# A change to a kernel

A Trainium2 kernel in raw Bass. Each change is traced through the code before it is run; then its result is given, and at the end why.

## The inputs

From the reference program:

~~~python
kernel_name = 'mk_perceiver_d2_seqx_r8_4ee57b'
~~~

The reference program's inputs, by name, type and shape:

~~~text
x: float32 [16, 64, 256]
ctx_512: float32 [16, 128, 64]
L0_xattn_Wq: float32 [2048, 256]
L0_xattn_w_kc_q: float32 [16, 128, 192]
L0_xattn_w_kc_kv: float32 [16, 128, 64]
L0_xattn_W_qr: float32 [16, 192, 64]
L0_xattn_W_kr: float32 [16, 64, 64]
L0_xattn_Wo: float32 [256, 2048]
L0_attn_c_attn_w: float32 [256, 768]
L0_attn_c_attn_b: float32 [768]
L0_attn_c_proj_w: float32 [256, 256]
L0_attn_c_proj_b: float32 [256]
L0_attn_cam_gate: float32 [128]
L0_attn_cam_w0: float32 [1]
L0_attn_cam_w1: float32 [1]
L0_ffn_w_gate: float32 [1024, 256]
L0_ffn_w_up: float32 [1024, 256]
L0_ffn_w_down: float32 [256, 1024]
L0_ffn_ln_weight: float32 [1024]
L1_xattn_Wq: float32 [2048, 256]
L1_xattn_w_kc_q: float32 [16, 128, 192]
L1_xattn_w_kc_kv: float32 [16, 128, 64]
L1_xattn_W_qr: float32 [16, 192, 64]
L1_xattn_W_kr: float32 [16, 64, 64]
L1_xattn_Wo: float32 [256, 2048]
L1_attn_W_Q: float32 [16, 256, 128]
L1_attn_b_Q: float32 [16, 128]
L1_attn_W_K: float32 [16, 256, 128]
L1_attn_b_K: float32 [16, 128]
L1_attn_W_V: float32 [16, 256, 128]
L1_attn_b_V: float32 [16, 128]
L1_attn_W_O: float32 [16, 128, 256]
L1_attn_b_O: float32 [256]
L1_ffn_w_gating: float32 [2, 256, 1024]
L1_ffn_w_linear: float32 [1024, 256]
~~~

## The kernel

This version passes the check below. Parts that the changes do not touch are left out, as marked.

~~~python
from contextlib import ExitStack
import numpy as np
import concourse.bass as bass
from concourse import mybir
ALU = mybir.AluOpType
ACT = mybir.ActivationFunctionType
AX = mybir.AxisListType
F32 = mybir.dt.float32
F16 = mybir.dt.float16
BF16 = mybir.dt.bfloat16
F8 = mybir.dt.float8e4
P = 128
B, S, D = 16, 64, 256
# ... lines 14 to 16 left out
TILES = B * S // P
CC = D // P
TH = TILES // 2
# ... lines 20 to 31 left out
def wait(eng, sem, value):
    if isinstance(value, int) and value <= 0:
        return
    eng.wait_ge(sem, value)
def settle(eng, n, passed):
    if not isinstance(n, int):
        eng.sem_inc(passed)
def accumulate(nc, out, factors):
    last = len(factors) - 1
    for n, (lhs, rhs) in enumerate(factors):
        mm = nc.tensor.matmul(out, lhs, rhs, start=(n == 0), stop=(n == last))
    return mm
def split_factors(hi, lo, other_hi, other_lo):
    return [(hi, other_hi), (hi, other_lo), (lo, other_hi)]
def normalise_steps(nc, g, tag, first_bank=6, store=None):
# ... lines 47 to 51 left out
    TWOS = TILES // 2
    def statistics(dve, q):
# ... lines 54 to 62 left out
        nc.vector.tensor_scalar(m.all_var[:, rows], m.all_moments[:, rows, 1], LN_EPS, None,
                                ALU.add).then_inc(moments_done, 1)
    def rstd(pool, q):
        pool.wait_ge(moments_done, q + 1)
        rows = slice(q * TH, (q + 1) * TH)
        nc.gpsimd.tensor_tensor(out=m.all_rstd[:, rows], in0=m.all_var[:, rows],
                                in1=m.minus_half[:].broadcast_to([P, TH]),
# ... lines 70 to 83 left out
    def high(act, k):
# ... lines 85 to 87 left out
        else:
            nc.scalar.activation(m.xt_hi[:, :, 2 * k:2 * k + 2, :], turn[k % 2], ACT.Copy).then_inc(hi_done, 1)
    def low(dve, k):
        dve.wait_ge(hi_done, k + 1)
        nc.vector.tensor_tensor(m.xt_lo[:, :, 2 * k:2 * k + 2, :], turn[k % 2],
                                m.xt_hi[:, :, 2 * k:2 * k + 2, :], ALU.subtract).then_inc(lo_done, 1)
# ... lines 94 to 117 left out
def rotate_keys_steps(nc, g, own):
# ... lines 119 to 127 left out
    def gpsimd(pool):
        hd = DC // 2
        cos = m.kcos[:].unsqueeze(1).broadcast_to([P, B, DC])
        sin = m.ksin[:].unsqueeze(1).broadcast_to([P, B, DC])
# ... lines 132 to 137 left out
        nc.gpsimd.tensor_tensor(out=m.kv2[:, :, 0, :], in0=m.kv2[:, :, 0, :], in1=crossed[:],
                                op=ALU.add).then_inc(rotated, 1)
# ... lines 140 to 163 left out
def pair_loop(eng, step):
    step(0, 0, 0, True)
    step(1, 1, 0, True)
    with eng.Fori(1, PAIRS // 2 - 1) as i:
# ... lines 168 to 191 left out
def prepare_attention_weights(nc, g, own):
    m, a = g.m, g.a
    raw = own.enter_context(nc.sbuf_tensor("raw_attn", [P, CC, 3 * D], F32))
    loaded, stepped = g.sem("attn_loaded"), g.sem("attn_stepped")
    def load(eng):
        eng.dma_start(raw[:], a["l0_attn_w"]).then_inc(loaded, 16)
        for dst, name in ((m.attn_proj, "l0_proj_w"), (m.qk_bias, "l0_qk_bias"), (m.cam_gate, "l0_gate_vec")):
            eng.dma_start(dst[:], a[name]).then_inc(g.l0_loaded, 16)
        for dst, name in ((m.v_bias, "l0_v_bias"), (m.proj_bias, "l0_proj_bias"), (m.cam_w0, "l0_w0"),
                          (m.cam_w1, "l0_w1"), (m.ln_weight, "l0_ln_weight")):
            n = dst.shape[1]
            eng.dma_start(dst[:], a[name].rearrange("(a n) -> a n", a=1).broadcast_to([P, n]))\
                .then_inc(g.l0_loaded, 16)
        eng.dma_start(m.mask[:], a["pair_mask"]).then_inc(g.l0_loaded, 16)
        eng.dma_start(m.ident_h[:], a["ident_h"]).then_inc(g.l0_loaded, 16)
    def split(pool):
        pool.wait_ge(loaded, 16)
        nc.gpsimd.tensor_scalar(m.attn_w_hi[:], raw[:], 1.0, 0.0, ALU.mult, ALU.add).then_inc(stepped, 1)
        pool.wait_ge(stepped, 1)
        nc.gpsimd.tensor_tensor(out=m.attn_w_lo[:], in0=raw[:], in1=m.attn_w_hi[:],
# ... lines 212 to 215 left out
def load_ffn_weights(nc, g, eng):
    for k, name in enumerate(("l0_gate", "l0_up", "l0_down")):
        eng.dma_start(g.m.raw_ffn[:, k, :], g.a[name]).then_inc(g.ffn_loaded, 16)
def ternary_weight_steps(nc, g, own):
# ... lines 220 to 229 left out
    def round_weights(pool):
# ... lines 231 to 238 left out
        after(nc.gpsimd.partition_all_reduce(size_all[:], size[:], P, bass.bass_isa.ReduceOp.add))
        after(nc.gpsimd.tensor_scalar(m.ffn_mean[:], size_all[:], 1.0 / (FFN * D), None, ALU.mult))
        after(nc.gpsimd.tensor_scalar(m.ffn_mean[:], m.ffn_mean[:], QUANT_EPS, None, ALU.max))
        after(nc.gpsimd.tensor_tensor(out=inverse[:], in0=m.ffn_mean[:], in1=minus_one[:], op=ALU.pow))
        for k in range(3):
            raw = m.raw_ffn[:, k, :]
            after(nc.gpsimd.tensor_scalar(raw, raw, inverse[:, k:k + 1], ROUND, ALU.mult, ALU.add))
            after(nc.gpsimd.tensor_scalar(raw, raw, -ROUND, 1.0, ALU.add, ALU.mult))
# ... lines 247 to 251 left out
def cross_project_plain(nc, g):
    m, a = g.m, g.a
    Q2 = DCQ // 2
    with ExitStack() as own:
        def sb(name, shape, dt):
            return own.enter_context(nc.sbuf_tensor(name, shape, dt))
# ... lines 258 to 295 left out
            def step(n, u, i, more):
                wait(sp, m_done, n - 1)
                wait(sp, o_done, n - 1)
                for dst, name in ((wqr, "l0_wqr"), (wkr, "l0_wkr"), (wkcq, "l0_wkcq"), (wq, "l0_wq"),
                                  (wkv, "l0_wkv"), (wo, "l0_wo")):
                    sp.dma_start(dst[u][:], a[name][n]).then_inc(loaded[u], 16)
                if isinstance(n, int) and n == 1:
                    keys.sync(sp)
                    prep.load(sp)
# ... lines 305 to 307 left out
        def _(pe):
# ... lines 309 to 322 left out
            def multiply_b(n, u):
                pe.wait_ge(a_kept, n + 1)
                wait(pe, b_kept, n)
                for h in range(2):
                    mm = accumulate(nc, bank_b[:, h, :],
# ... lines 328 to 338 left out
            def project(n, u, half):
                pe.wait_ge(m_lo, n + 1)
                wait(pe, lat.lo_done, 2 * (2 * n + half - 1))
                factors = []
                for c in range(CC):
                    xs = [x[:, c, half * TH:(half + 1) * TH, :] for x in (m.xt_hi, m.xt_lo)]
                    factors += split_factors(fold_hi[u][:, c, :], fold_lo[u][:, c, :], *xs)
                accumulate(nc, g.bank[4 + half][:], factors).then_inc(q_done, 1)
            def step(n, u, i, more):
                v = 1 - u
                if more:
                    multiply_a(n + 1, v, i + u)
                    multiply_o(n + 1, v)
                project(n, u, 0)
                if more:
                    multiply_b(n + 1, v)
                project(n, u, 1)
                if more:
                    multiply_m(n + 1, v)
# ... lines 358 to 387 left out
            def step(n, u, i, more):
                v = 1 - u
                if more:
                    keep_a(n + 1)
                    keep_o(n + 1)
                lat.high(act, n, u, 0)
                if more:
                    keep_b(n + 1)
                lat.high(act, n, u, 1)
                if more:
                    keep_m(n + 1, v)
# ... lines 399 to 411 left out
            def step(n, u, i, more):
                lat.low(dve, n, u, 0)
                lat.low(dve, n, u, 1)
                if more:
                    keep_m(n + 1, 1 - u)
# ... lines 417 to 421 left out
def cross_attention(nc, g, tag, load_ahead=None):
    m = g.m
    HP = PAIRS // 2
    with ExitStack() as own:
        def sb(name, shape, dt):
            return own.enter_context(nc.sbuf_tensor(f"{tag}_{name}", shape, dt))
# ... lines 428 to 434 left out
        scored, maxed, exped = g.sem(f"{tag}_scored"), g.sem(f"{tag}_maxed"), g.sem(f"{tag}_exped")
        inverted, normed = g.sem(f"{tag}_inverted"), g.sem(f"{tag}_normed")
        turned, turn_kept = g.sem(f"{tag}_turned"), g.sem(f"{tag}_turn_kept")
        keys_kept, mixed, mix_kept = g.sem(f"{tag}_keys"), g.sem(f"{tag}_mixed"), g.sem(f"{tag}_mix_kept")
        out_done, added = g.sem(f"{tag}_out"), g.sem(f"{tag}_added")
# ... lines 440 to 442 left out
        mix_bank, out_bank = g.bank[4][:], g.bank[5][:, 0:D]
# ... lines 444 to 448 left out
        def tile_loop(eng, step, after=lambda i: None):
            step(0, True, False, False)
            step(1, True, True, False)
            with eng.Fori(2, TILES) as i:
                step(i, True, True, True)
            after(TILES - 1)
            step(TILES, False, True, True)
            after(TILES)
            step(TILES + 1, False, False, True)
            after(TILES + 1)
        @block.tensor
        def _(pe):
            def step(i, head, middle, tail):
                for u in range(2):
# ... lines 463 to 471 left out
                    if tail and u == 0:
                        pe.wait_ge(mix_kept, 2 * i - 2)
                        wait(pe, added, i - 2)
                        accumulate(nc, out_bank,
                                   [(ctx_t[:, n, :, :].rearrange("p b s -> p (b s)"), m.out_mat[:, n, :])
                                    for n in range(PAIRS)]).then_inc(out_done, 1)
                    if head:
                        for q in range(2):
                            wait(pe, exped, 2 * j + q - 1)
                            for n in range(HP):
                                at = 2 * (q * HP + n)
                                lhs = m.q_stack[:, j, at:at + 2, :]
                                mm = accumulate(nc, score_bank[q][:, n, :],
                                                [(lhs, m.kvt_hi[:, j, :]), (lhs, m.kvt_lo[:, j, :])])
                            mm.then_inc(scored, 1)
                    if middle:
# ... lines 488 to 494 left out
                        mm.then_inc(mixed, 1)
# ... lines 496 to 498 left out
        def _(act):
            def step(i, head, middle, tail):
                for u in range(2):
                    j = 2 * i + u
                    if head:
                        for q in range(2):
                            act.wait_ge(maxed, 2 * j + q + 1)
                            wait(act, turned, 2 * j + q - 3)
                            for n in range(q * HP, (q + 1) * HP):
                                e = nc.scalar.activation(probs[u][:, n, :], score_bank[q][:, n - q * HP, :],
                                                         ACT.Exp, bias=neg_max[u][:, n:n + 1],
                                                         accum_out=total[u][:, n:n + 1])
                            e.then_inc(exped, 1)
# ... lines 512 to 514 left out
        def _(pool):
            def step(i, head, middle, tail):
                for u in range(2):
                    j = 2 * i + u
                    if head:
                        wait(pool, mixed, j - 1)
                        nc.gpsimd.tensor_copy(keys[u][:], m.kv2[:, j, 0, :]).then_inc(keys_kept, 1)
                    if head:
                        for q in range(2):
                            at = slice(q * HP, (q + 1) * HP)
                            pool.wait_ge(inverted, 2 * j + q + 1)
                            nc.gpsimd.tensor_tensor(
                                out=probs[u][:, at, :], in0=probs[u][:, at, :],
                                in1=inverse[u][:, at].unsqueeze(2).broadcast_to([P, HP, L]),
                                op=ALU.mult).then_inc(normed, 1)
# ... lines 530 to 532 left out
        def _(dve):
# ... lines 534 to 539 left out
            def step(i, head, middle, tail):
                for u in range(2):
                    j, b = 2 * i + u, 2 * i + u - 2
                    if middle:
                        for q in range(2):
                            at = slice(q * HP, (q + 1) * HP)
                            dve.wait_ge(turned, 2 * b + q + 1)
                            wait(dve, mixed, b - 1)
                            nc.vector.tensor_copy(probs_t[u][:, at, :], turn_bank[q]).then_inc(turn_kept, 1)
                    if (head, middle)[u == 0]:
                        invert(j - 1, 1 - u)
                    if head:
                        for q in range(2):
                            at = slice(q * HP, (q + 1) * HP)
                            dve.wait_ge(scored, 2 * j + q + 1)
                            wait(dve, exped, 2 * j + q - 3)
                            nc.vector.tensor_reduce(neg_max[u][:, at], score_bank[q], AX.X, ALU.max,
                                                    negate=True).then_inc(maxed, 1)
                    if tail and u == 1:
                        t = i - 2
                        dve.wait_ge(out_done, t + 1)
                        nc.vector.tensor_tensor(m.x[:, t, :], m.x[:, t, :], out_bank,
                                                ALU.add).then_inc(added, 1)
                    if middle:
                        dve.wait_ge(mixed, b + 1)
# ... lines 565 to 568 left out
            def after(i):
                if i == TILES - 1:
                    ln.statistics(dve, 0)
                elif i == TILES:
                    ln.scale(dve, 0)
                elif i == TILES + 1:
# ... lines 575 to 578 left out
def self_attention_cam(nc, g):
    m = g.m
    SCALE = 1.0 / float(np.sqrt(D // H))
    with ExitStack() as own:
        def sb(name, shape, dt=F32):
            return own.enter_context(nc.sbuf_tensor(f"sa_{name}", shape, dt))
        qk = [sb(f"qk{u}", [P, 4, P]) for u in range(2)]
# ... lines 586 to 591 left out
        inverse = [sb(f"inverse{w}", [P, 1]) for w in range(2)]
        cam = [sb(f"cam{u}", [P, P]) for u in range(2)]
        ctx_t = sb("ctx_t", [P, CC, P])
        layer_weight, sig = sb("layer_weight", [P, 1]), sb("sig", [P, 1])
        qk_done, v_done = g.sem("sa_qk_done"), g.sem("sa_v_done")
        qk_kept, v_kept = g.sem("sa_qk_kept"), g.sem("sa_v_kept")
        scored = [g.sem(f"sa_scored{w}") for w in range(2)]
        maxed = [g.sem(f"sa_maxed{w}") for w in range(2)]
        exped = [g.sem(f"sa_exped{w}") for w in range(2)]
        inverted = [g.sem(f"sa_inverted{w}") for w in range(2)]
        normed = [g.sem(f"sa_normed{w}") for w in range(2)]
        turned = [g.sem(f"sa_turned{w}") for w in range(2)]
        turn_kept = [g.sem(f"sa_turn_kept{w}") for w in range(2)]
        cam_done, cam_tanh, cam_kept = g.sem("sa_cam_done"), g.sem("sa_cam_tanh"), g.sem("sa_cam_kept")
        mixed, mix_kept = g.sem("sa_mixed"), g.sem("sa_mix_kept")
        out_done, added, biased = g.sem("sa_out"), g.sem("sa_added"), g.sem("sa_biased")
        weighed = g.sem("sa_weighed")
        qk_bank = g.bank[0][:].rearrange("p (k n) -> p k n", k=4)
        v_bank, out_bank = g.bank[1][:, 0:D], g.bank[1][:, D:2 * D]
        score_bank = [g.bank[2][:, 0:P], g.bank[5][:, 0:P]]
        turn_bank = [g.bank[3][:, 0:P], g.bank[6][:, 0:P]]
        cam_bank = g.bank[4][:, 0:P]
        mix_bank = g.bank[7][:, 0:D].rearrange("p (c n) -> p c n", c=CC)
# ... lines 615 to 626 stand in the diff
            nc.gpsimd.tensor_tensor(out=m.x[:], in0=m.x[:],
                                    in1=m.proj_bias[:].unsqueeze(1).broadcast_to([P, TILES, D]),
                                    op=ALU.add).then_inc(biased, 1)
            prep.round_weights(pool)
        @block.tensor
        def _(pe):
            def turn(w, t):
# ... lines 634 to 657 stand in the diff
                    accumulate(nc, score_bank[1], [(qk[z][:, 0, :], qk[z][:, 2, :]),
                                                   (qk[z][:, 1, :], qk[z][:, 3, :]),
                                                   (cam[z][:], qk[z][:, 2, :])]).then_inc(scored[1], 1)
                if head:
                    pe.wait_ge(qk_kept, i + 1)
# ... lines 663 to 672 stand in the diff
                    for c in range(CC):
                        mm = nc.tensor.matmul(mix_bank[:, c, :], v[z][:, c * P:(c + 1) * P], probs_t[1][:],
                                              start=True, stop=True)
                    mm.then_inc(mixed, 1)
                if head:
                    pe.wait_ge(turn_kept[0], i + 1)
                    pe.wait_ge(v_kept, i + 1)
                    wait(pe, cam_tanh, i)
                    nc.tensor.matmul(cam_bank, v[u][:, 0:P], probs_t[0][:],
                                     start=True, stop=True).then_inc(cam_done, 1)
                if tail:
# ... lines 684 to 689 stand in the diff
            act.wait_ge(weighed, 1)
            nc.scalar.activation(sig[:], layer_weight[:], ACT.Exp, scale=-1.0).then_inc(weighed, 1)
            for k in range(2):
                prep.size_of(act, k)
            def softmax_exp(w, t):
                act.wait_ge(maxed[w], t + 1)
                wait(act, turned[w], t)
                nc.scalar.activation(probs[w][:], masked[w][:], ACT.Exp, bias=neg_max[w][:], scale=-1.0,
                                     accum_out=total[w][:]).then_inc(exped[w], 1)
            def keep_turned(w, t, used):
# ... lines 700 to 706 stand in the diff
                    wait(act, scored[1], t - 1)
                    nc.scalar.activation(cam[z][:], cam_bank, ACT.Tanh,
                                         scale=m.cam_gate[:]).then_inc(cam_tanh, 1)
                    softmax_exp(1, t)
                if head:
                    softmax_exp(0, i)
                if tail:
                    keep_turned(1, t, mixed)
                if head:
                    keep_turned(0, i, cam_done)
                    if isinstance(i, int) and i == 0:
                        prep.size_of(act, 2)
                if tail:
                    act.wait_ge(mixed, t + 1)
                    wait(act, out_done, t)
                    nc.scalar.activation(ctx_t[:], mix_bank, ACT.Copy).then_inc(mix_kept, 1)
            tile_loop(act, step)
        @block.vector
        def _(dve):
            dve.wait_ge(g.l0_loaded, 16 * L0_LOADS)
            nc.vector.scalar_tensor_tensor(layer_weight[:], m.cam_w1[:], 0.5, m.cam_w0[:],
                                           ALU.mult, ALU.add).then_inc(weighed, 1)
            dve.wait_ge(weighed, 2)
            nc.vector.tensor_scalar(sig[:], sig[:], 1.0, None, ALU.add).then_inc(weighed, 1)
            dve.wait_ge(weighed, 3)
            nc.vector.reciprocal(layer_weight[:], sig[:]).then_inc(weighed, 1)
            dve.wait_ge(weighed, 4)
            def softmax_max(w, t):
                dve.wait_ge(g.l0_loaded, 16 * L0_LOADS)
                dve.wait_ge(scored[w], t + 1)
                wait(dve, exped[w], t)
                nc.vector.tensor_tensor_reduce(
                    out=masked[w][:], in0=score_bank[w], in1=m.mask[:], scale=-SCALE, scalar=BIG,
                    op0=ALU.add, op1=ALU.min, accum_out=neg_max[w][:]).then_inc(maxed[w], 1)
            def softmax_norm(w, t):
                dve.wait_ge(exped[w], t + 1)
                nc.vector.reciprocal(inverse[w][:], total[w][:]).then_inc(inverted[w], 1)
# ... lines 744 to 777 stand in the diff
    FT, TWOS = FFN // P, TILES // 2
    with ExitStack() as own:
        def sb(name, shape, dt=F32):
            return own.enter_context(nc.sbuf_tensor(f"tf_{name}", shape, dt))
        rounded = sb("rounded", [P, TILES, D])
        x_int = sb("x_int", [P, TILES, D], BF16)
        x_t = sb("x_t", [P, CC, TILES, P], BF16)
        largest, x_inv, x_scale = sb("largest", [P, TILES]), sb("x_inv", [P, TILES]), sb("x_scale", [P, TILES])
        gate_scale, up_scale = sb("gate_scale", [P, TILES]), sb("up_scale", [P, TILES])
        gate = [sb(f"gate{u}", [P, 2, 512]) for u in range(2)]
        h = [sb(f"h{u}", [P, 2, FFN]) for u in range(2)]
        square = sb("square", [P, FFN])
        squares, mean_sq, rms = sb("squares", [P, TILES]), sb("mean_sq", [P, TILES]), sb("rms", [P, TILES])
        factor, h_max, h_inv = sb("factor", [P, TILES]), sb("h_max", [P, TILES]), sb("h_inv", [P, TILES])
        h_scale, down_scale = sb("h_scale", [P, TILES]), sb("down_scale", [P, TILES])
        h_int = [sb(f"h_int{u}", [P, 2, FFN], BF16) for u in range(2)]
# ... lines 794 to 800 left out
        down_done, added = g.sem("tf_down"), g.sem("tf_added")
# ... lines 802 to 812 left out
        def _(pool):
            ln.gpsimd(pool)
            for k in range(TWOS):
# ... lines 816 to 821 left out
                nc.gpsimd.tensor_tensor(out=rms[:, rows], in0=mean_sq[:, rows],
                                        in1=m.minus_half[:].broadcast_to([P, 2]),
                                        op=ALU.pow).then_inc(rms_done, 1)
        @block.tensor
        def _(pe):
# ... lines 827 to 834 left out
            def gate_up(t):
                for q in range(2):
                    cols = slice(q * 512, (q + 1) * 512)
                    wait(pe, silued, 2 * (t - 1) + q + 1)
                    accumulate(nc, gate_bank[q], [(x_t[:, c, t, :], m.ffn_w[0][:, c, cols])
                                                  for c in range(CC)]).then_inc(gated, 1)
                    wait(pe, multiplied, 2 * (t - 1) + q + 1)
                    accumulate(nc, up_bank[q], [(x_t[:, c, t, :], m.ffn_w[1][:, c, cols])
                                                for c in range(CC)]).then_inc(upped, 1)
            def down(t):
# ... lines 845 to 851 left out
                wait(pe, added, t - 1)
                accumulate(nc, down_bank[t % 2], [(h_t[t % 2][:, c, :], m.ffn_w[2][:, c, :])
# ... lines 854 to 863 left out
            for t in range(TILES - 4, TILES):
                down(t)
        @block.scalar
        def _(act):
# ... lines 868 to 885 left out
            for t in range(TILES):
# ... lines 887 to 893 left out
            for t in range(TILES - 4, TILES):
                keep_h(t)
        @block.vector
        def _(dve):
            def round_rows(q):
# ... lines 899 to 911 left out
                for t in range(q * TH, (q + 1) * TH):
                    nc.vector.tensor_scalar(rounded[:, t, :], m.all_xn[:, t, :], x_inv[:, t:t + 1], ROUND,
                                            ALU.mult, ALU.add)
# ... lines 915 to 924 left out
            def mean_squares(k):
# ... lines 926 to 931 left out
                nc.vector.tensor_scalar(mean_sq[:, rows], mean_sq[:, rows], 1.0 / FFN, RMS_EPS,
                                        ALU.mult, ALU.add).then_inc(mean_done, 1)
            def round_h(k):
# ... lines 935 to 952 left out
                for e in range(2):
                    nc.vector.tensor_scalar(h[u][:, e, :], h[u][:, e, :], h_scale[:, 2 * k + e:2 * k + e + 1],
                                            ROUND, ALU.mult, ALU.add)
# ... lines 956 to 959 left out
            def add(t):
                dve.wait_ge(down_done, t + 1)
                nc.vector.scalar_tensor_tensor(m.x[:, t, :], down_bank[t % 2], down_scale[:, t:t + 1],
                                               m.x[:, t, :], ALU.mult, ALU.add).then_inc(added, 1)
# ... lines 964 to 971 left out
            for k in range(TWOS):
# ... lines 973 to 978 left out
                if k >= 2:
                    add(2 * k - 4)
                    add(2 * k - 3)
            mean_squares(TWOS - 1)
            round_h(TWOS - 1)
            for t in range(TILES - 4, TILES):
                add(t)
def load_rotary_pair(nc, g, eng, n, u):
    m = g.m
    for dst, name in ((m.wq, "l1_wq"), (m.wkcq1, "l1_wkcq"), (m.wqr1, "l1_wqr"), (m.wkr, "l1_wkr"),
                      (m.wkv, "l1_wkv"), (m.wo, "l1_wo")):
        eng.dma_start(dst[u][:], g.a[name][n]).then_inc(g.r1_loaded[u], 16)
def cross_project_rotary(nc, g):
    m, a = g.m, g.a
    NCH = 2 * DCQ // P
    with ExitStack() as own:
        def sb(name, shape, dt=F32):
            return own.enter_context(nc.sbuf_tensor(f"r1_{name}", shape, dt))
# ... lines 997 to 1028 left out
            def step(n, u, i, more):
                for k in range(STEPS):
                    pool.wait_ge(turned_high, STEPS * n + k + 1)
                    wait(pool, big_used, STEPS * n + k - 2)
                    nc.gpsimd.tensor_tensor(out=turned_lo[k % NCH][:], in0=turned_q[k % NCH][:],
                                            in1=turned_hi[k % NCH][:], op=ALU.subtract).then_inc(turned_low, 1)
# ... lines 1035 to 1039 left out
            def step(n, u, i, more):
                if isinstance(n, int) and n < 2:
                    return
                sp.wait_ge(g_done, n - 1)
                sp.wait_ge(a_done, n - 1)
                sp.wait_ge(o_done, n - 1)
                load_rotary_pair(nc, g, sp, n, u)
            pair_loop(sp, step)
        @block.tensor
        def _(pe):
# ... lines 1050 to 1074 left out
            def big(n, u, k):
                half, c = k // NCH, k % NCH
                wait(pe, rotated, STEPS * n + k - 1)
                factors = []
                for q in range(CC):
                    xs = [x[:, q, half * TH:(half + 1) * TH, :] for x in (m.xt_hi, m.xt_lo)]
                    ws = [w[u][:, q, c * P:(c + 1) * P] for w in (big_hi, big_lo)]
                    factors += split_factors(*ws, *xs)
                accumulate(nc, big_bank[k % 2][:], factors).then_inc(big_done, 1)
            def fold(n, u, k):
# ... lines 1085 to 1088 left out
                factors = []
                for w in range(2):
                    factors += split_factors(fold_hi[u][:, w, c, :], fold_lo[u][:, w, c, :],
                                             turned_hi[c][:, w, :], turned_lo[c][:, w, :])
                for e, (lhs, rhs) in enumerate(factors):
                    mm = nc.tensor.matmul(g.bank[6 + half][:], lhs, rhs, start=(c == 0 and e == 0),
                                          stop=(c == NCH - 1 and e == len(factors) - 1))
                mm.then_inc(big_used, 1)
            def step(n, u, i, more):
                v = 1 - u
                pe.wait_ge(g_lo, n + 1)
                pe.wait_ge(a_kept, n + 1)
                for k in range(STEPS):
                    big(n, u, k)
                    if more and k == 2:
                        multiply_g(n + 1, v, i + u)
                    if more and k == 3:
                        multiply_a(n + 1, v)
                    if more and k == 4:
                        multiply_o(n + 1, v)
                    if k >= 2:
                        fold(n, u, k - 2)
                    elif not (isinstance(n, int) and n == 0):
                        fold(n - 1, v, STEPS + k - 2)
# ... lines 1113 to 1144 left out
            def step(n, u, i, more):
                v = 1 - u
                for k in range(STEPS):
                    high(n, k)
                    if k == 1 and not (isinstance(n, int) and n == 0):
                        lat.high(act, n - 1, v, 1)
                    if more and k == 2:
                        keep_g(n + 1, v)
                    if more and k == 3:
                        keep_a(n + 1, v)
                    if k == 4:
                        lat.high(act, n, u, 0)
                        if more:
                            keep_o(n + 1)
# ... lines 1159 to 1165 left out
        def _(dve):
# ... lines 1167 to 1179 left out
            def rotate(n, k):
# ... lines 1181 to 1183 left out
                for w, table in enumerate((qcos, qsin)):
                    ins = nc.vector.tensor_tensor(
                        turned_q[k % NCH][:, w, :].rearrange("p (b s) -> p b s", b=BH), src,
                        table[:, k % NCH, :].unsqueeze(1).broadcast_to([P, BH, S]), ALU.mult)
                ins.then_inc(rotated, 1)
            def step(n, u, i, more):
                v = 1 - u
                for k in range(STEPS):
                    rotate(n, k)
                    if k == 1 and not (isinstance(n, int) and n == 0):
                        lat.low(dve, n - 1, v, 1)
                    if more and k == 2:
                        keep_g(n + 1, v)
                    if more and k == 3:
                        keep_a(n + 1, v)
                lat.low(dve, n, u, 0)
# ... lines 1200 to 1209 left out
def load_rotary_attention(nc, g, eng):
    m, a = g.m, g.a
    for v in range(2):
        eng.dma_start(m.ra_raw[v][:], a["l1_attn_w"][v]).then_inc(g.ra_loaded[v], 16)
        eng.dma_start(m.ra_bias[v][:], a["l1_attn_b"][v]).then_inc(g.ra_bias_loaded[v], 16)
        eng.dma_start(m.ra_v_bias[v][:], a["l1_attn_bv"][v]).then_inc(g.ra_v_bias_loaded[v], 16)
    for dst, name in ((m.ra_cos, "rcos"), (m.ra_sin, "rsin"), (m.ra_mask, "causal_mask")):
        eng.dma_start(dst[:], a[name]).then_inc(g.ra_tables, 16)
    eng.dma_start(m.ra_out_bias[:], a["l1_attn_bo"].rearrange("(a n) -> a n", a=1).broadcast_to([P, D]))\
        .then_inc(g.ra_tables, 16)
    eng.dma_start(m.ra_wo[:], a["l1_attn_wo"]).then_inc(g.ra_wo_loaded, 16)
def self_attention_rotary(nc, g):
# ... lines 1222 to 1224 left out
    with ExitStack() as own:
        def sb(name, shape, dt=F32):
            return own.enter_context(nc.sbuf_tensor(f"ra_{name}", shape, dt))
        raw, bias, v_bias, wo = m.ra_raw, m.ra_bias, m.ra_v_bias, m.ra_wo
# ... lines 1229 to 1246 left out
        qk_done, v_done, v_kept = g.sem("ra_qk_done"), g.sem("ra_v_done"), g.sem("ra_v_kept")
        crossing, roped = g.sem("ra_crossing"), g.sem("ra_roped")
        scored, maxed, exped = g.sem("ra_scored"), g.sem("ra_maxed"), g.sem("ra_exped")
        inverted, normed = g.sem("ra_inverted"), g.sem("ra_normed")
        turned, turn_kept = g.sem("ra_turned"), g.sem("ra_turn_kept")
        mixed, z_high, mix_kept = g.sem("ra_mixed"), g.sem("ra_z_high"), g.sem("ra_mix_kept")
        wo_high, wo_low = g.sem("ra_wo_high"), g.sem("ra_wo_low")
        HQ = H // 4
        out_done, added = g.sem("ra_out"), g.sem("ra_added")
        qk_bank = [g.bank[0], g.bank[1]]
        v_bank = g.bank[2][:].rearrange("p (t n) -> p t n", t=TH)
# ... lines 1258 to 1260 left out
        out_bank = [g.bank[k][:].rearrange("p (t n) -> p t n", t=2) for k in (6, 7)]
        block = own.enter_context(nc.Block())
        UNITS = 2 * H
        def unit_loop(eng, step):
            for n in range(4):
                step(n, n % 4, 0)
            with eng.Fori(1, UNITS // 4 - 1) as i:
# ... lines 1268 to 1276 left out
        def _(sp):
            def load(h, v):
# ... lines 1279 to 1287 left out
                if not isinstance(h, int) or h >= 4:
                    sp.wait_ge(v_bias_loaded[v], 16)
                    sp.wait_ge(mix_kept, 2 * (h - 3))
                    sp.dma_start(v_bias[v][:], a["l1_attn_bv"][h - 2]).then_inc(v_bias_loaded[v], 16)
            for h in (2, 3):
                load(h, h % 2)
            with sp.Fori(2, H // 2) as i:
# ... lines 1295 to 1305 left out
        def _(pool):
# ... lines 1307 to 1312 left out
            nc.gpsimd.tensor_tensor(out=m.x[:], in0=m.x[:],
                                    in1=out_bias[:].unsqueeze(1).broadcast_to([P, TILES, D]),
                                    op=ALU.add).then_inc(biased, 1)
            def step(n, f, i):
                project, score, mix, out = stages(n)
                e = f % 2
                if project:
                    for k in range(2):
                        pool.wait_ge(crossing, 2 * n + k + 1)
                        nc.gpsimd.tensor_tensor(out=direct[e][k][:], in0=direct[e][k][:],
                                                in1=crossed[k][:], op=ALU.add).then_inc(roped, 1)
                if score:
                    pool.wait_ge(inverted, n)
                    nc.gpsimd.tensor_tensor(out=probs[1 - e][:], in0=probs[1 - e][:],
                                            in1=inverse[1 - e][:].unsqueeze(2).broadcast_to([P, TH, P]),
                                            op=ALU.mult).then_inc(normed, 1)
                following = next_head(n, f, i)
                if following:
                    split_low(*following[:2])
                if isinstance(n, int) and n < 4:
                    heads = slice(n * HQ, (n + 1) * HQ)
                    pool.wait_ge(wo_high, n + 1)
                    nc.gpsimd.tensor_tensor(out=wo_lo[:, heads, :], in0=wo[:, heads, :], in1=wo_hi[:, heads, :],
                                            op=ALU.subtract).then_inc(wo_low, 1)
            unit_loop(pool, step)
        @block.tensor
        def _(pe):
            def project_to(n, v, rows, k):
                wait(pe, crossing, 2 * n + k - 1)
                factors = []
                for c in range(CC):
                    xs = [x[:, c, rows, :] for x in (m.xt_hi, m.xt_lo)]
                    factors += split_factors(w_hi[v][:, k, c, :], w_lo[v][:, k, c, :], *xs)
                accumulate(nc, qk_bank[k][:], factors).then_inc(qk_done, 1)
            def step(n, f, i):
# ... lines 1348 to 1354 left out
                if score:
                    pe.wait_ge(roped, 2 * n)
                    wait(pe, maxed, n - 1)
# ... lines 1358 to 1360 left out
                    mm.then_inc(scored, 1)
# ... lines 1362 to 1369 left out
                if out:
                    pe.wait_ge(mix_kept, n - 2)
                    pe.wait_ge(wo_low, 1 if isinstance(n, int) and n < 4 else 4)
                    head = out_head(n, f, i)
                    for q in range(2):
                        wait(pe, added, 2 * (n - 4) + q + 1)
                        for t in range(2):
                            mm = accumulate(nc, out_bank[q][:, t, :], split_factors(
                                z_hi[1 - e][:, 2 * q + t, :], z_lo[1 - e][:, 2 * q + t, :],
                                wo_hi[:, head, :], wo_lo[:, head, :]))
                        mm.then_inc(out_done, 1)
                if project:
                    wait(pe, v_kept, n)
                    for t in range(TH):
                        factors = []
                        for c in range(CC):
                            xs = [x[:, c, e * TH + t, :] for x in (m.xt_hi, m.xt_lo)]
                            factors += split_factors(*xs, w_hi[v][:, 2, c, :], w_lo[v][:, 2, c, :])
                        mm = accumulate(nc, v_bank[:, t, :], factors)
                    mm.then_inc(v_done, 1)
                if mix:
# ... lines 1391 to 1395 left out
                    mm.then_inc(mixed, 1)
# ... lines 1397 to 1402 left out
        def _(act):
            def split_high(h, v, trips):
                act.wait_ge(loaded[v], 16 * trips)
                wait(act, v_done, 2 * (h - 1))
                nc.scalar.activation(w_hi[v][:], raw[v][:], ACT.Copy).then_inc(w_high, 1)
            def step(n, f, i):
# ... lines 1409 to 1413 left out
                if mix:
                    act.wait_ge(turned, n - 1)
                    wait(act, mixed, n - 2)
                    nc.scalar.activation(probs_t[:], turn_bank, ACT.Copy).then_inc(turn_kept, 1)
                if score:
                    act.wait_ge(maxed, n)
# ... lines 1420 to 1425 left out
                if project:
                    act.wait_ge(v_done, n + 1)
                    wait(act, mixed, n - 3)
                    nc.scalar.activation(v_sb[f][:], v_bank, ACT.Copy).then_inc(v_kept, 1)
                if mix:
                    act.wait_ge(mixed, n - 1)
# ... lines 1432 to 1434 left out
                    nc.scalar.activation(z_hi[e][:], mix_bank.rearrange("p (t n) -> p t n", t=TH),
                                         ACT.Identity, bias=v_bias[v][:]).then_inc(z_high, 1)
# ... lines 1437 to 1443 left out
        def _(dve):
            def rope(n, e, v, i, k):
                dve.wait_ge(bias_loaded[v], 16 * (i + 1))
                dve.wait_ge(qk_done, 2 * n + k + 1)
                wait(dve, scored, n - 1)
                wait(dve, roped, 2 * n + k - 1)
                src = qk_bank[k][:].rearrange("p (b s) -> p b s", b=BH)
                for dst, lo, out_lo, table, rows in (
                        (direct[e][k], 0, 0, cos, P), (crossed[k], HD, 0, sin, HD),
                        (crossed[k], 0, HD, sin, HD)):
                    ins = nc.vector.scalar_tensor_tensor(
                        dst[out_lo:out_lo + rows].rearrange("p t (b s) -> p (t b) s", b=2),
                        src[lo:lo + rows], bias[v][lo:lo + rows, k:k + 1],
                        table[lo:lo + rows].unsqueeze(1).broadcast_to([rows, BH, S]),
                        ALU.add, ALU.mult)
                ins.then_inc(crossing, 1)
            def step(n, f, i):
# ... lines 1461 to 1464 left out
                if score:
                    for t in range(TH):
                        if t == 0:
                            wait(dve, exped, n - 2)
                            dve.wait_ge(tables, 64)
                            dve.wait_ge(scored, n)
# ... lines 1471 to 1475 left out
                    ins.then_inc(maxed, 1)
                if project:
                    rope(n, e, v, i, 1)
                if out:
                    u = 1 - e
                    for q in range(2):
# ... lines 1482 to 1484 left out
                        wait(dve, added, 2 * (n - 4) + q + 1)
                        nc.vector.tensor_tensor(m.x[:, at, :], m.x[:, at, :], out_bank[q],
                                                ALU.add).then_inc(added, 1)
# ... lines 1488 to 1491 left out
                if mix:
                    dve.wait_ge(z_high, n - 1)
                    nc.vector.scalar_tensor_tensor(z_lo[e][:], mix_bank.rearrange("p (t n) -> p t n", t=TH),
                                                   v_bias[((f + 2) % 4) // 2][:], z_hi[e][:],
                                                   ALU.add, ALU.subtract).then_inc(mix_kept, 1)
            dve.wait_ge(tables, 64)
            unit_loop(dve, step)
def gated_ffn_fp8(nc, g):
    m, a = g.m, g.a
    FT = FFN // P
    with ExitStack() as own:
        def sb(name, shape, dt=F32):
            return own.enter_context(nc.sbuf_tensor(f"gf_{name}", shape, dt))
# ... lines 1505 to 1516 left out
        down_done, down_kept, added = g.sem("gf_down"), g.sem("gf_down_kept"), g.sem("gf_added")
# ... lines 1518 to 1532 left out
        def _(sp):
            def step(i, u):
                if has(i, 4):
                    sp.wait_ge(added, i - 3)
                    sp.dma_start(a["out"].rearrange("(t p) d -> t p d", p=P)[i - 4], m.x[:, i - 4, :])\
                        .then_inc(stored, 16)
            tile_loop(sp, step)
            sp.wait_ge(stored, 16 * TILES)
# ... lines 1541 to 1545 left out
            def step(i, u):
                v = 1 - u
                if has(i, 0):
                    for q in range(2):
                        cols = slice(q * 512, (q + 1) * 512)
                        wait(pe, gate_kept, 2 * (i - 1) + q + 1)
                        accumulate(nc, gate_bank[q], [(x8[:, c, i, :], w8[0][:, c, cols])
                                                      for c in range(CC)]).then_inc(gated, 1)
                        wait(pe, up_kept, 2 * (i - 1) + q + 1)
                        accumulate(nc, up_bank[q], [(x8[:, c, i, :], w8[1][:, c, cols])
                                                    for c in range(CC)]).then_inc(upped, 1)
                if has(i, 3):
                    pe.wait_ge(h_kept, i - 2)
                    wait(pe, down_kept, i - 3)
                    accumulate(nc, down_bank, [(h8[v][:, c, :], w8[2][:, c, :])
                                               for c in range(FT)]).then_inc(down_done, 1)
                if has(i, 2):
                    pe.wait_ge(multiplied, 2 * (i - 2) + 2)
                    wait(pe, h_kept, i - 2)
                    for c in range(FT):
                        mm = nc.tensor.transpose(h_bank[:, c, :], h[u][:, c // 4, c % 4 * P:(c % 4 + 1) * P],
                                                 m.ident_h[:])
                    mm.then_inc(h_turned, 1)
# ... lines 1569 to 1573 left out
        def _(act):
            def step(i, u):
                v = 1 - u
                if has(i, 0):
                    for q in range(2):
                        act.wait_ge(upped, 2 * i + q + 1)
                        wait(act, multiplied, 2 * (i - 2) + q + 1)
                        nc.scalar.activation(up[u][:, q, :], up_bank[q], ACT.Copy).then_inc(up_kept, 1)
                        act.wait_ge(gate_kept, 2 * i + q + 1)
                        nc.scalar.activation(gate_act[u][:, q, :], gate[q][:],
                                             ACT.Gelu_apprx_tanh).then_inc(gelued, 1)
                if has(i, 3):
                    act.wait_ge(down_done, i - 2)
                    wait(act, added, i - 4)
                    nc.scalar.activation(down[v][:], down_bank, ACT.Copy).then_inc(down_kept, 1)
# ... lines 1589 to 1595 left out
        def _(dve):
            def step(i, u):
                v = 1 - u
                if has(i, 3):
                    dve.wait_ge(h_turned, i - 2)
                    wait(dve, down_done, i - 4)
                    nc.vector.tensor_scalar(h8[v][:], h_bank, F8_MAX, -F8_MAX,
                                            ALU.min, ALU.max, saturate=False).then_inc(h_kept, 1)
                if has(i, 0):
                    for q in range(2):
                        dve.wait_ge(gated, 2 * i + q + 1)
                        wait(dve, gelued, 2 * (i - 1) + q + 1)
                        nc.vector.tensor_copy(gate[q][:], gate_bank[q]).then_inc(gate_kept, 1)
                if has(i, 1):
                    for q in range(2):
                        dve.wait_ge(gelued, 2 * (i - 1) + q + 1)
                        dve.wait_ge(up_kept, 2 * (i - 1) + q + 1)
                        wait(dve, h_turned, i - 3 + 1)
                        nc.vector.tensor_tensor(h[v][:, q, :], gate_act[v][:, q, :], up[v][:, q, :],
                                                ALU.mult).then_inc(multiplied, 1)
                if has(i, 4):
                    dve.wait_ge(down_kept, i - 3)
                    nc.vector.tensor_tensor(m.x[:, i - 4, :], m.x[:, i - 4, :], down[u][:],
                                            ALU.add).then_inc(added, 1)
# ... lines 1620 to 1629 left out
def build_program(nc, a, phases=99):
    with ExitStack() as ctx:
        def sb(name, shape, dt=F32):
            return ctx.enter_context(nc.sbuf_tensor(name, shape, dt))
        bank = [ctx.enter_context(nc.psum_tensor(f"bank{k}", [P, 512], F32)) for k in range(8)]
        m = Fields()
        m.x = sb("x_res", [P, TILES, D])
        m.xt_hi, m.xt_lo = sb("xt_hi", [P, CC, TILES, P], F16), sb("xt_lo", [P, CC, TILES, P], F16)
# ... lines 1638 to 1652 left out
        g.m, g.a, g.bank = m, a, bank
# ... lines 1654 to 1659 left out
        g.passed = ctx.enter_context(nc.semaphore("passed"))
# ... lines 1661 to 1666 left out
        if phases >= 1:
            with ExitStack() as layer:
                def lb(name, shape, dt=F32):
                    return layer.enter_context(nc.sbuf_tensor(f"l0_{name}", shape, dt))
# ... lines 1671 to 1799 left out
~~~

## The check

Each version is built for the chip and then run in the instruction-level simulator with its race detector on. The run must end, and the outputs must be finite and agree with the reference within bounds. A version can fail by a data race, a semaphore race, a deadlock, NaN or inf, wrong values, a read of memory that it has not written, or a refusal by the build. The simulator fills memory that was never written with NaN and refuses most reads of bytes that still belong to an earlier tile. The race detector takes semaphore waits and drains, with what follows from them, as order. Queue order serves between TensorE's matmuls and transposes, except in the row-tile case below; on another engine it does not order a compute instruction's write after an earlier compute instruction's read, whatever the distance. It also counts as data races, when nothing orders them, two engines on one PSUM bank and 32-partition quadrant, reads included; two matmuls from different row tiles of one tiling mode into one bank and quadrant; and two Pool instructions in which different Q7 cores both read or both write the same 16 partitions, the cores being counted from each operand's start partition. A wait on an engine's compute instruction covers its earlier compute instructions. Most reads of SBUF or PSUM bytes last written under another tensor's name are refused, padding included.

## Change 1, to the kernel above

~~~diff
--- before.py
+++ after.py
@@ -615,12 +615,14 @@
         prep = ternary_weight_steps(nc, g, own)
         block = own.enter_context(nc.Block())
         def tile_loop(eng, step):
-            step(0, 0, True, False)
-            step(1, 1, True, True)
-            with eng.Fori(1, TILES // 2) as k:
-                step(2 * k, 0, True, True)
-                step(2 * k + 1, 1, True, True)
-            step(TILES, 0, False, True)
+            step(0, 0, True, False, True)
+            step(1, 1, True, True, True)
+            with eng.Fori(1, TILES // 2 - 1) as k:
+                step(2 * k, 0, True, True, True)
+                step(2 * k + 1, 1, True, True, True)
+            step(TILES - 2, 0, True, True, True)
+            step(TILES - 1, 1, True, True, False)
+            step(TILES, 0, False, True, False)
         @block.gpsimd
         def _(pool):
             pool.wait_ge(g.l0_loaded, 16 * L0_LOADS)
@@ -634,24 +636,25 @@
                 pe.wait_ge(normed[w], t + 1)
                 wait(pe, turn_kept[w], t)
                 nc.tensor.transpose(turn_bank[w], probs[w][:], m.ident[:]).then_inc(turned[w], 1)
-            def step(i, u, head, tail):
-                t, z = i - 1, 1 - u
-                if head:
-                    wait(pe, qk_kept, i)
-                    for k in range(4):
-                        factors = []
-                        for c in range(CC):
-                            ws = [w[:, c, k * P:(k + 1) * P] for w in (m.attn_w_hi, m.attn_w_lo)]
-                            factors += split_factors(*ws, m.xt_hi[:, c, i, :], m.xt_lo[:, c, i, :])
-                        mm = accumulate(nc, qk_bank[:, k, :], factors)
-                    mm.then_inc(qk_done, 1)
-                    wait(pe, added, i - 1)
-                    wait(pe, v_kept, i)
+            def project_qk(i):
+                wait(pe, qk_kept, i)
+                for k in range(4):
                     factors = []
                     for c in range(CC):
-                        ws = [w[:, c, 2 * D:3 * D] for w in (m.attn_w_hi, m.attn_w_lo)]
-                        factors += split_factors(m.xt_hi[:, c, i, :], m.xt_lo[:, c, i, :], *ws)
-                    accumulate(nc, v_bank, factors).then_inc(v_done, 1)
+                        ws = [w[:, c, k * P:(k + 1) * P] for w in (m.attn_w_hi, m.attn_w_lo)]
+                        factors += split_factors(*ws, m.xt_hi[:, c, i, :], m.xt_lo[:, c, i, :])
+                    mm = accumulate(nc, qk_bank[:, k, :], factors)
+                mm.then_inc(qk_done, 1)
+            def project_v(i):
+                wait(pe, added, i - 2)
+                wait(pe, v_kept, i)
+                factors = []
+                for c in range(CC):
+                    ws = [w[:, c, 2 * D:3 * D] for w in (m.attn_w_hi, m.attn_w_lo)]
+                    factors += split_factors(m.xt_hi[:, c, i, :], m.xt_lo[:, c, i, :], *ws)
+                accumulate(nc, v_bank, factors).then_inc(v_done, 1)
+            def step(i, u, head, tail, ahead):
+                t, z = i - 1, 1 - u
                 if tail:
                     pe.wait_ge(cam_kept, t + 1)
                     wait(pe, maxed[1], t)
@@ -663,10 +666,14 @@
                     wait(pe, maxed[0], i)
                     nc.tensor.matmul(score_bank[0], qk[u][:, 0, :], qk[u][:, 2, :],
                                      start=True, stop=True).then_inc(scored[0], 1)
+                if ahead:
+                    project_qk(i + 1)
                 if tail:
                     turn(1, t)
                 if head:
                     turn(0, i)
+                if ahead:
+                    project_v(i + 1)
                 if tail:
                     pe.wait_ge(turn_kept[1], t + 1)
                     wait(pe, mix_kept, t)
@@ -684,6 +691,8 @@
                     pe.wait_ge(mix_kept, t + 1)
                     accumulate(nc, out_bank, [(ctx_t[:, c, :], m.attn_proj[:, c, :])
                                               for c in range(CC)]).then_inc(out_done, 1)
+            project_qk(0)
+            project_v(0)
             tile_loop(pe, step)
         @block.scalar
         def _(act):
@@ -700,7 +709,7 @@
                 act.wait_ge(turned[w], t + 1)
                 wait(act, used, t)
                 nc.scalar.activation(probs_t[w][:], turn_bank[w], ACT.Copy).then_inc(turn_kept[w], 1)
-            def step(i, u, head, tail):
+            def step(i, u, head, tail, ahead):
                 t, z = i - 1, 1 - u
                 if tail:
                     act.wait_ge(cam_done, t + 1)
@@ -744,34 +753,40 @@
                 dve.wait_ge(inverted[w], t + 1)
                 nc.vector.tensor_scalar(probs[w][:], probs[w][:], inverse[w][:], None,
                                         ALU.mult).then_inc(normed[w], 1)
-            def step(i, u, head, tail):
+            def keep_qk(i, u):
+                dve.wait_ge(qk_done, i + 1)
+                wait(dve, scored[1], i - 1)
+                nc.vector.tensor_tensor(qk[u][:], qk_bank, m.qk_bias[:].unsqueeze(2).broadcast_to([P, 4, P]),
+                                        ALU.add).then_inc(qk_kept, 1)
+            def keep_v(i, u):
+                dve.wait_ge(v_done, i + 1)
+                wait(dve, mixed, i - 1)
+                nc.vector.tensor_tensor(v[u][:], v_bank, m.v_bias[:], ALU.add).then_inc(v_kept, 1)
+            def step(i, u, head, tail, ahead):
                 t, z = i - 1, 1 - u
                 if tail:
                     dve.wait_ge(cam_tanh, t + 1)
                     nc.vector.tensor_scalar(cam[z][:], cam[z][:], layer_weight[:], None,
                                             ALU.mult).then_inc(cam_kept, 1)
-                if head:
-                    dve.wait_ge(qk_done, i + 1)
-                    wait(dve, scored[1], i - 1)
-                    nc.vector.tensor_tensor(qk[u][:], qk_bank,
-                                            m.qk_bias[:].unsqueeze(2).broadcast_to([P, 4, P]),
-                                            ALU.add).then_inc(qk_kept, 1)
                 if tail:
                     softmax_max(1, t)
                 if head:
                     softmax_max(0, i)
-                    dve.wait_ge(v_done, i + 1)
-                    wait(dve, mixed, i - 1)
-                    nc.vector.tensor_tensor(v[u][:], v_bank, m.v_bias[:], ALU.add).then_inc(v_kept, 1)
+                if ahead:
+                    keep_qk(i + 1, z)
                 if tail:
                     softmax_norm(1, t)
                 if head:
                     softmax_norm(0, i)
+                if ahead:
+                    keep_v(i + 1, z)
                 if tail:
                     dve.wait_ge(out_done, t + 1)
                     dve.wait_ge(biased, 1)
                     nc.vector.tensor_tensor(m.x[:, t, :], m.x[:, t, :], out_bank,
                                             ALU.add).then_inc(added, 1)
+            keep_qk(0, 0)
+            keep_v(0, 0)
             tile_loop(dve, step)
 def ternary_ffn(nc, g):
     m = g.m
~~~

### Trace

1. Hunks in order.
- `tile_loop` gains `ahead`. `Fori(1, TILES // 2 - 1)` now covers steps 2 to 5 (TILES = 16·64/128 = 8). Steps 6 and 7 are peeled, and `ahead` is true for steps 0 to 6.
- PE: the qk and v projections become `project_qk` (bank 0, `qk_kept`, `qk_done`) and `project_v` (`v_bank` = bank 1 columns 0:256, `v_kept`, `v_done`). The `added` wait goes from `i - 1` to `i - 2`.
- PE step: `project_qk(i + 1)` comes after the scores, `project_v(i + 1)` after the turns.
- PE prologue: `project_qk(0)`, `project_v(0)`.
- ACT step: signature only.
- DVE: `keep_qk` writes `qk[u]`, `keep_v` writes `v[u]`. They are called as `(i + 1, z)`, with a prologue `(0, 0)`.

2. Counts. Projections and keeps run for tile 0 in the prologue and for tiles 1 to 7 in steps 0 to 6, which makes 8 each. Head steps are 0 to 7 and tail steps are 1 to 8. Parity holds: step 6 has u = 0, step 7 has u = 1, step 8 has u = 0. Tile i+1 goes to slot z = 1 − u = (i+1) % 2. No new buffers or operands appear.

3. New orders within step i, with t = i − 1.
- PE: score1(t), score0(i), project_qk(i+1), turn(1,t), turn(0,i), project_v(i+1), mix(t), cam(i), out(t).
- DVE: cam scale(t), max1(t), max0(i), keep_qk(i+1), norm1(t), norm0(i), keep_v(i+1), add(t).

4. Is there a cycle on the qk side? `keep_qk(i+1)` waits for `qk_done` ≥ i+2 and `scored[1]` ≥ i. PE's `project_qk(i+1)` waits for `qk_kept` ≥ i+1, given by `keep_qk(i)` in DVE step i−1. The two scores before it wait for `cam_kept`, `maxed[1]` ≥ t, `qk_kept` ≥ i+1 and `maxed[0]` ≥ i. All come from earlier DVE work. `turn` waits for `normed`, which follows `keep_qk`, and `project_qk` is issued before `turn`. The chain has no cycle.

5. Is there a cycle on the v side? `keep_v(i+1)` waits for `v_done` ≥ i+2 and `mixed` ≥ i. `mixed` reaches i with mix(t) of the same step, which needs `turn_kept[1]` ≥ t+1 from ACT and `mix_kept` ≥ t. ACT's `keep_turned(1, t, mixed)` needs `turned[1]` ≥ t+1 and `mixed` ≥ t, both reachable. `project_v(i+1)` waits for `added` ≥ i−1, which add(i−2) gives in DVE step i−1, and for `v_kept` ≥ i+1 from the same step. cam(i) waits for `v_kept` ≥ i+1 and `cam_tanh` ≥ i. out(t) needs `mix_kept` from ACT only. At i = 0 the `added` and `mixed` waits are skipped by `wait`. Nothing here waits on later work, so no deadlock arises.

6. SBUF `qk[z]`. `keep_qk(i+1)` overwrites tile i−1's slot. Its readers are score0(i−1) and score1(i−1). `wait(dve, scored[1], i - 1)` with argument i+1 demands `scored[1]` ≥ i, which is score1(i−1), the later of the two PE readers. That line closes it. Bank 0 is rewritten only after `wait(pe, qk_kept, i)`, here ≥ i+1, so the read of tile i has finished.

7. SBUF `v[z]`. `keep_v(i+1)` overwrites tile i−1's slot, read by cam(i−1) and mix(i−1). `wait(dve, mixed, i - 1)` becomes `mixed` ≥ i, which is mix(i−1), issued after cam(i−1). Both readers are covered.

8. Bank 1. `v_bank, out_bank = g.bank[1][:, 0:D], g.bank[1][:, D:2 * D]` share one bank over all 128 partitions. The Trainium skill, PSUM — Partial Sum Buffer, states that two engines on one bank and quadrant collide even on disjoint columns, and the check counts that as a data race. The accesses are PE writes project_v(n) and out(t), and DVE reads keep_v(n) and add(t). Four pairs need order.

9. project_v(i+1) against earlier DVE reads. The last ones are keep_v(i) and add(i−2), in DVE step i−1. `v_kept` ≥ i+1 and `added` ≥ i−1 cover both. For i = 2: project_v(3) waits for `added` ≥ 1 (add(0), DVE step 1) and `v_kept` ≥ 3. add(i−1) follows out(i−1), which PE issues after project_v(i+1), so `out_done` ≥ t+1 covers it. The new `i - 2` is right for this pair.

10. keep_v(i+1) against project_v(i+1) is ordered by `v_done`, and against project_v(i+2) by `v_kept`. Against out(i−2): DVE waited for `out_done` ≥ i−1 in step i−1. All are ordered.

11. out(t) against keep_v(i+1) in the same step: does anything order them? In the old code, keep_v(i) was the step's bank 1 read, and cam(i)'s `pe.wait_ge(v_kept, i + 1)` stood before out(t) and covered it. That wait is unchanged, but the read in step i is now keep_v(i+1), which raises `v_kept` to i+2.
Step 1 by hand (t = 0, u = 1, z = 0):
- PE runs project_v(2) (`v_done` = 3), then mix(0) (`mixed` = 1).
- PE runs cam(1) after `turn_kept[0]` ≥ 2, `v_kept` ≥ 2 (keep_v(1), DVE step 0) and `cam_tanh` ≥ 1.
- PE runs out(0) after `pe.wait_ge(mix_kept, t + 1)`, the only wait between `if tail:` and the `accumulate` into `out_bank`.
- DVE's keep_v(2) starts after `v_done` ≥ 3 and `mixed` ≥ 1, and reads bank 1 columns 0:256.

What PE knows of DVE before out(0): `normed[0]` ≥ 2 through turn(0,1), which is norm0(1), the DVE instruction just before keep_v(2). `mix_kept` = 1 comes from ACT's `ctx_t` copy, which waited for `mixed` ≥ 1 and `out_done` ≥ 0. ACT's earlier waits reach DVE only up to `maxed` and, through `turned`, `normed`. None reaches keep_v(2).
In the other direction, keep_v(2) waits for nothing after mix(0). DVE's `out_done` wait comes after it, before add(0).
So mix(0) releases both keep_v(2) and, via ACT, out(0), with no order between them. The PE write to columns 256:512 and the DVE read of columns 0:256 fall in the same bank and quadrants.

12. The same pair recurs in steps 2 to 6: step 4 has out(3) against keep_v(5), with PE holding only `v_kept` ≥ 5 where 6 is needed. Step 0 has no tail, and steps 7 and 8 have no `keep_v`.

13. out(t) against add(t−1): for steps up to 6, project_v(i+1) waited for `added` ≥ i−1 = t, which covers it. Step 7 has no `project_v`. out(6) needs `added` ≥ 6, but the last direct wait was `added` ≥ 5 in project_v(7). Indirectly, score1(6) waits for `cam_kept` ≥ 7, from DVE's cam scale in step 7, issued after add(5) in step 6. A wait on an engine's compute instruction covers its earlier compute instructions. Step 8 likewise has `cam_kept` ≥ 8 after add(6). This pair holds to the end.

14. Accumulation flags. The groups in bank 1 open and close in PE order without interleaving, and `start=True` clears bits rather than data, so values are unaffected. The prologue reads `attn_w_hi` and `xt_hi` as PE's first work in the block, with no wait, exactly where step 0 read them before. keep_qk(0) follows `dve.wait_ge(g.l0_loaded, 16 * L0_LOADS)`, so the biases have landed.

15. Weighing. Counts, slots and SBUF reuse close, and no cycle exists. One fault stands: out(t) writing bank 1 is unordered with keep_v(i+1) reading bank 1, first at step 1 with out(0) and keep_v(2). The missing order is structural and holds on every schedule, although ACT's copy may in practice delay out(0) past the read. The race detector should report a PSUM bank conflict between TensorE and VectorE.

Verdict before the run: it fails with a data race (chance of passing: 6 in 100).

### Result

The version failed with a data race.

~~~text
PsumBankConflict: PSUM bank conflict (core 0): PE WRITE(bank1) and the earlier DVE READ(bank1) both use PSUM bank 1, partitions 0-31, and nothing orders them: the earlier instruction is DVE instruction #246 and engine PE is only synchronized with DVE instructions through #245.
Prior Instruction I-2398 : DVE TensorTensor wait:S[sa_mixed]>=1 out=[dt.float32@sa_v0_set:[[256, 128], [1, 256]]] in=[dt.float32@bank1_set:[[512, 128], [1, 256]], dt.float32@l0_v_bias_set:[[256, 128], [1, 256]]] op=AluOpType.add  update:S[sa_v_kept]++1
Current Instruction I-1944 :  PE Matmult wait:S[sa_mix_kept]>=1 out=[dt.float32@bank1_set+256:[[512, 128], [1, 256]]] in=[dt.float32@l0_attn_proj_set:[[512, 128], [1, 256]], dt.float32@sa_ctx_t_set:[[256, 128], [1, 128]]] start_tensor_calc=True stop_tensor_calc=False tile_size=(128, 128) tile_position=(0, 0) 
~~~

## Trying a fix

Step 11 found this. The PE write of `bank1_set+256` with wait `sa_mix_kept>=1` is out(0); DVE #246, reading bank 1 into `sa_v0_set` after `sa_mixed>=1`, is keep_v(2). PE's coverage through #245 ends at norm0(1). Before out(t), PE must wait for `v_kept` ≥ i+2 wherever `ahead` is true.

~~~diff
--- before.py
+++ after.py
@@ -690,4 +690,6 @@
                 if tail:
                     pe.wait_ge(mix_kept, t + 1)
+                    if ahead:
+                        pe.wait_ge(v_kept, i + 2)
                     accumulate(nc, out_bank, [(ctx_t[:, c, :], m.attn_proj[:, c, :])
                                               for c in range(CC)]).then_inc(out_done, 1)
~~~

`keep_v(i + 1, z)` raises `v_kept` to i+2, so out(t) now follows its read of bank 1. That keep needs only project_v(i+1), mix(t) and DVE work before add(t), none of which waits for out(t), so no cycle appears. Step 6 asks for 8, the full count; steps 7 and 8 skip the wait and inherit it. The risk left is a second fault hidden behind the first, which printed waits do not suggest. Chance of passing: 92 in 100.

The patched version passed the check.

The run confirms that the data race is gone and that the count is reached without deadlock; the patched version was not run on a chip. It cures the fault: PE's write now follows the DVE read. The two must not overlap in one bank and quadrant, so one of them has to come first, and the patch puts keep_v(i+1) first. The try's "PE must wait" is too strong, since the opposite order would also do: DVE could wait for `out_done` ≥ i before keep_v(i+1) where the step has a tail, for instance by moving its `dve.wait_ge(out_done, t + 1)` up. By the printed code that makes no cycle, since out(t) needs `v_kept` only up to i+1; this version was not run. A separate bank for `out_bank` is not free here, since the printed lines of this phase already use all eight banks.

## Why change 1 failed

The deciding rule comes from the Trainium skill, PSUM — Partial Sum Buffer, and the check enforces it: two engines on one bank and quadrant need order even on disjoint columns. Before the change, `pe.wait_ge(v_kept, i + 1)` ahead of the `cam_bank` matmul covered the only `v_bank` read of step i.

On a chip, an overlap would raise `PSUM_COLLISION` (status 1004) and can corrupt the read; whether the timing overlaps is not run.

The trace in hindsight. Step 11 decided it: it named the pair and the one count by which PE's wait falls short. Step 12's count for steps 2 to 6 holds as well.

Step 14's remark on the prologue reads of `attn_w_hi` and `xt_hi` rested on the old code reading them at the same place, with the ordering of their writers in left-out lines. The patched version keeps that prologue, which settles it for the simulator. Step 15's remark that ACT's copy may delay out(0) past the read did not affect the report and stays open for a chip (not run).

To carry over. When a software-pipelining change moves a PSUM read one tile ahead, list every tensor that shares its bank and recount each wait that used to order the other engine's access to that bank. A wait left at `i + 1` covers the previous tile's read, not the moved one.
